# A change to a kernel

A Trainium2 kernel in raw Bass. Each change is traced through the code before it is run; then its result is given, and at the end why.

## The inputs

The reference program's inputs, by name, type and shape:

~~~text
x: float32 [50000, 256]
src: int32 [50000]
dst: int32 [50000]
edge_type_2: int32 [50000]
L0_gnn_W_rel: float32 [2, 256, 256]
L0_gnn_b_rel: float32 [2, 256]
L0_gnn_W_ih: float32 [1024, 256]
L0_gnn_b_ih: float32 [1024]
L0_gnn_b_hh: float32 [1024]
L0_gnn_W1: float32 [128, 256]
L0_gnn_b1: float32 [128]
L0_gnn_W2: float32 [128, 128]
L0_gnn_b2: float32 [128]
L0_gnn_W3: float32 [256, 128]
L0_gnn_b3: float32 [256]
~~~

## The kernel

This version passes the check below. Parts that the changes do not touch are left out, as marked.

~~~python
import concourse.bass as bass
from concourse import mybir
from contextlib import ExitStack
F32 = mybir.dt.float32
F32R = mybir.dt.float32r
F16 = mybir.dt.float16
I32 = mybir.dt.int32
ALU = mybir.AluOpType
ACT = mybir.ActivationFunctionType
P = 128
D = 256
KH = D // P
NODES = 50000
EDGES = 50000
NUM_REL = 2
LN_EPS = 1e-5
BLOCKS = 4
ROWS = 125
COLS = EDGES // BLOCKS // ROWS
PAIR = 2 * P
BLOCK_PAIRS = (ROWS * COLS + 2 * (PAIR - 1)) // PAIR
BLOCK_TILES = 2 * BLOCK_PAIRS
# ... lines 23 to 29 stand in the diff
AGG_PART = AGG_ROWS // P * D
ZERO_REPS = 48
ZERO_W = AGG_PART // ZERO_REPS
assert ZERO_W * ZERO_REPS == AGG_PART
ZERO_DMAS = 6
UNIT = 512
# ... lines 36 to 41 stand in the diff
    def __init__(self, j, u, unroll):
        self.j, self.u, self.unroll = j, u, unroll
# ... lines 44 to 50 left out
    def slot(self, ring):
        assert self.unroll % ring == 0
        return self.u % ring
    def turn(self, ring):
        return self.j * (self.unroll // ring) + self.u // ring
    def within(self, count):
        return not isinstance(self.j, int) or 0 <= self.n < count
def wait_from(eng, sem, value):
    if not isinstance(value, int) or value > 0:
        eng.wait_ge(sem, value)
def run_steps(eng, first, loop_from, loop_to, last, unroll, step):
    for n in range(first, loop_from):
        step(At(0, n, unroll))
    with eng.Fori(loop_from // unroll, loop_to // unroll) as j:
        for u in range(unroll):
            step(At(j, u, unroll))
    for n in range(loop_to, last):
        step(At(0, n, unroll))
def build(nc, x, src, dst, rel, w_rel, b_rel, w_ih, b_ih, b_hh, w1, b1, w2, b2, w3, b3, out):
    ctx = ExitStack()
    with ctx:
        ctx.enter_context(nc.allow_non_contiguous_dma(reason="bias columns, once"))
        def sb(name, shape, dt=F32):
            return ctx.enter_context(nc.sbuf_tensor(name, shape, dt))
        def sem(name):
            return ctx.enter_context(nc.semaphore(name))
# ... lines 77 to 89 stand in the diff
        src_slot = sb("src_slot", [P, TILES], I32)
        dst_slot = sb("dst_slot", [P, TILES])
        pair_rel = sb("pair_rel", [1, PAIRS], I32)
        REL_W = KH * 2 * D
        relT = sb("relT", [P, NUM_REL * REL_W], F16)
        relT_v = relT[:, :].rearrange("p (r k s o) -> p r k s o", r=NUM_REL, k=KH, s=2)
        ihT = sb("ihT", [P, KH, 2, CHUNKS * P], F32R)
# ... lines 97 to 104 stand in the diff
        b1_col = sb("b1_col", [P, 1])
        b2_col = sb("b2_col", [P, 1])
        b3_all = sb("b3_all", [P, D])
        src_ring = sb("src_ring", [P, 4, 2], I32)
        dst_ring = sb("dst_ring", [P, 4, PAIR])
        xg = sb("xg", [P, 4, 2, D])
        stats = sb("stats", [P, 2, 2, 6])
# ... lines 112 to 129 stand in the diff
        def tmp(name, shape, dt=F32):
            return prep_ctx.enter_context(nc.sbuf_tensor(name, shape, dt))
        upper = tmp("upper", [P, P])
        zeros = tmp("zeros", [P, ZERO_W])
        edge_i = tmp("edge_i", [ROWS, 3, BLOCKS, COLS], I32)
# ... lines 135 to 138 left out
        prefix = tmp("prefix", [P, 4 * BLOCKS])
        slot_a = tmp("slot_a", [ROWS, BLOCKS, COLS])
        slot_b = tmp("slot_b", [ROWS, BLOCKS, COLS])
        slot_i = tmp("slot_i", [ROWS, BLOCKS, COLS], I32)
# ... lines 143 to 153 stand in the diff
        ih_nat = tmp("ih_nat", [P, CHUNKS, D])
        w1_nat = tmp("w1_nat", [P, D])
        w2_nat = tmp("w2_nat", [P, RH])
        w3_nat = tmp("w3_nat", [P, KH, RH])
        brel_row = tmp("brel_row", [2, NUM_REL * D])
        brel_hi = tmp("brel_hi", [2, NUM_REL * D], F16)
# ... lines 160 to 180 left out
        edges_in = sem("edges_in")
        weights_in = sem("weights_in")
        consts = sem("consts")
        zero_tile = sem("zero_tile")
        agg_zeroed = sem("agg_zeroed")
# ... lines 186 to 193 stand in the diff
        dst_turned = sem("dst_turned")
        dst_row_ready = sem("dst_row_ready")
# ... lines 196 to 202 left out
        dst_loaded = [sem(f"dst_loaded{i}") for i in range(4)]
        gathered = [sem(f"gathered{i}") for i in range(4)]
        scattered = sem("scattered")
# ... lines 206 to 211 stand in the diff
        normed = sem("normed")
        s_turned = sem("s_turned")
# ... lines 214 to 227 stand in the diff
        agg_loaded = [sem(f"agg_loaded{i}") for i in range(2)]
        x_loaded = [sem(f"x_loaded{i}") for i in range(2)]
# ... lines 230 to 251 left out
        def weight_groups():
# ... lines 253 to 257 left out
            for k in range(KH):
                for part in range(2):
                    cs = range(part * CHUNKS // 2, (part + 1) * CHUNKS // 2)
                    cols = slice(part * half, (part + 1) * half)
# ... lines 262 to 275 left out
        B_T, B_H, B_M, B_G = (bank[0:2], bank[2:4], bank[4:6], bank[6:8])
        N_T, N_C, N_X, N_Y = (bank[0:2], bank[2:5], bank[5], bank[6:8])
        EDGE_RUN = dict(loop_from=8, loop_to=PAIRS - 8, unroll=4)
# ... lines 279 to 285 left out
        def _(sp):
            for i, t in enumerate((src, dst, rel)):
                sp.dma_start(edge_i[:, i, :, :], t.rearrange("(b p c) -> p b c", b=BLOCKS, c=COLS)).then_inc(edges_in, 16)
            for r in range(NUM_REL):
                sp.dma_start(rel_nat[:, r, :, :], w_rel[r, :, :].rearrange("(c p) i -> p c i", p=P)).then_inc(weights_in, 16)
            for c, row in enumerate(CHUNK_ROWS):
                sp.dma_start(ih_nat[:, c, :], w_ih[row:row + P, :]).then_inc(weights_in, 16)
# ... lines 293 to 299 stand in the diff
            sp.dma_start(b1_col[:, :], b1.rearrange("(p c) -> p c", c=1)).then_inc(weights_in, 16)
            sp.dma_start(b2_col[:, :], b2.rearrange("(p c) -> p c", c=1)).then_inc(weights_in, 16)
            sp.dma_start(b3_all[:, :], b3.partition_broadcast(P)).then_inc(weights_in, 16)
            sp.wait_ge(dst_row_ready, 1)
            sp.dma_start(dst_rows.rearrange("(b t) p -> t b p", b=BLOCKS), dst_row_sb[:, :, :]).then_inc(dst_rows_stored, 16)
            sp.wait_ge(src_slots_ready, BLOCKS)
            sp.wait_ge(dst_rows_stored, 16)
            def step(at):
                k = at + 6
                if k.within(PAIRS):
                    wait_from(sp, gathered[k.slot(4)], k.turn(4) * 32)
# ... lines 311 to 317 stand in the diff
            run_steps(sp, -6, last=PAIRS, step=step, **EDGE_RUN)
            sp.wait_ge(scattered, 32 * PAIRS)
            def node_step(at):
                k = at + 2
                if k.within(UNITS):
                    wait_from(sp, a_turned, k.n - 1)
                    sp.dma_start(agg_in[:, k.slot(2), :, :], unit_view(agg, k.n)).then_inc(agg_loaded[k.slot(2)], 16)
                k = at
                if k.within(UNITS):
                    wait_from(sp, xb_ready, k.n - 1)
                    sp.dma_start(x_in[:, k.slot(2), :, :], unit_view(x, k.n)).then_inc(x_loaded[k.slot(2)], 16)
                k = at - 3
                if k.within(UNITS):
                    sp.wait_ge(y_ready, k.n + 1)
                    if isinstance(k.n, int) and k.n == UNITS - 1:
                        sp.wait_ge(stored[(k - 1).slot(2)], 16 * ((k - 1).turn(2) + 1))
                    sp.dma_start(unit_view(out, k.n), y[:, k.slot(2), :, :]).then_inc(stored[k.slot(2)], 16)
            run_steps(sp, -2, last=UNITS + 3, step=node_step, **NODE_RUN)
            for s in range(2):
# ... lines 337 to 344 stand in the diff
                           allow_small_or_imprecise_dtypes=True)
            nc.gpsimd.iota(spare_row[:, :], [[P, 2]], base=NODES, channel_multiplier=1,
                           allow_small_or_imprecise_dtypes=True)
            nc.gpsimd.iota(pair_start[:, :, :], [[0, BLOCKS], [PAIR, BLOCK_PAIRS]], base=0, channel_multiplier=0,
                           allow_small_or_imprecise_dtypes=True)
# ... lines 350 to 355 stand in the diff
                    pool.wait_ge(idx_ready, k.n + 1)
                    pool.wait_ge(summed_ready, k.n + 1)
                    if isinstance(k.n, int) and k.n == 0:
# ... lines 359 to 361 left out
                    for t in range(2):
                        nc.gpsimd.indirect_dma_start(
                            out=agg[:, :],
                            out_offset=bass.IndirectOffsetOnAxis(ap=scatter_idx[:, k.slot(4), t:t + 1], axis=0),
                            in_=summed[:, k.slot(2), t, :], in_offset=None, compute_op=ALU.add).then_inc(scattered, 16)
                k = at + 4
                if k.within(PAIRS):
                    pool.wait_ge(src_loaded[k.slot(4)], 16 * (k.turn(4) + 1))
                    wait_from(pool, normed, k.n - 3)
                    pool.sem_inc(gathers_cleared, 1)
                    for t in range(2):
                        nc.gpsimd.indirect_dma_start(
                            out=xg[:, k.slot(4), t, :], out_offset=None, in_=x[:, :],
# ... lines 375 to 381 stand in the diff
                    pool.wait_ge(x_loaded[k.slot(2)], 16 * (k.turn(2) + 1))
                    wait_from(pool, y_ready, k.n - 1)
                    nc.gpsimd.tensor_tensor(xb[:, k.slot(2), :, :], x_in[:, k.slot(2), :, :],
                                            b3_all[:, :].unsqueeze(1).to_broadcast([P, UT, D]), ALU.add).then_inc(xb_ready, 1)
            run_steps(pool, 1, last=UNITS + 1, step=node_step, **NODE_RUN)
# ... lines 387 to 392 stand in the diff
                act.dma_start(agg_z[:, i * per:(i + 1) * per, :],
                              zeros[:, :].unsqueeze(1).to_broadcast([P, per, ZERO_W])).then_inc(agg_zeroed, 16)
            for g, (_, targets) in enumerate(GROUPS):
                act.wait_ge(w_turned, g + 1)
                for lo, hi, to_hi, _, k in targets:
# ... lines 398 to 439 stand in the diff
                act.wait_ge(chunk_done, k.n * CHUNKS + c + 1)
                col = CHUNK_ROWS[c] // P
                nc.scalar.activation(to[:, half, :], N_C[c % 3][:, :], fn,
                                     bias=gate_b[:, col:col + 1]).then_inc(gate_ready, 1)
# ... lines 444 to 446 left out
            def node_step(at):
# ... lines 448 to 452 left out
                if k.within(UNITS):
                    act.wait_ge(x1_done, k.n + 1)
                    nc.scalar.activation(x1[:, :], N_X[:, :], ACT.Relu, bias=b1_col[:, 0:1]).then_inc(x1_f_ready, 1)
# ... lines 456 to 465 left out
                if k.within(UNITS):
                    act.wait_ge(x2_done, k.n + 1)
                    nc.scalar.activation(x2[:, :], N_X[:, :], ACT.Relu, bias=b2_col[:, 0:1]).then_inc(x2_f_ready, 1)
# ... lines 469 to 473 left out
        def _(dve):
            done = [0]
            def chained(ins):
                done[0] += 1
                ins.then_inc(prep, 1)
                dve.wait_ge(prep, done[0])
            nc.vector.memset(zeros[:, :], 0.0).then_inc(zero_tile, 1)
# ... lines 481 to 488 stand in the diff
                last = nc.vector.tensor_scalar(is_rel[:, r, :, :], rel_f[:, :, :], float(r), None, ALU.is_equal)
            chained(last)
            for r in range(NUM_REL):
                for b in range(BLOCKS):
                    last = nc.vector.tensor_tensor_scan(cum[:, r, b, :], is_rel[:, r, b, :], zeros[0:ROWS, 0:COLS], 0.0,
# ... lines 494 to 511 stand in the diff
            for b in range(BLOCKS):
                nc.vector.tensor_scalar(slot_a[:, b, :], cum[:, 0, b, :], prefix[0:ROWS, b:b + 1],
                                        -1.0 - BLOCK_SLOTS, ALU.add, ALU.add)
# ... lines 515 to 527 left out
            chained(nc.vector.tensor_copy(lane_f[:, :], tile_i[:, :, :].rearrange("p b c -> p (b c)")))
            for g, (_, targets) in enumerate(GROUPS):
                dve.wait_ge(w_hi, g + 1)
# ... lines 531 to 569 stand in the diff
                last = nc.vector.tensor_copy(dst_row_sb[:, b, :], bank[4][0:BLOCK_TILES, b * P:(b + 1) * P])
            last.then_inc(dst_row_ready, 1)
            dve.wait_ge(dst_slots_ready, BLOCKS)
# ... lines 573 to 646 stand in the diff
            def hidden(k, half):
                dve.wait_ge(tcell_ready, k.n * KH + half + 1)
                nc.vector.tensor_tensor(hn[:, half, :], g_o[:, half, :], tcell[:, half, :], ALU.mult).then_inc(hn_f_ready, 1)
# ... lines 650 to 652 left out
            def hidden_lo(k, half):
                dve.wait_ge(hn_hi_ready, k.n * KH + half + 1)
                nc.vector.tensor_tensor(hn_lo[:, k.slot(2), half, :], hn[:, half, :], hn_hi[:, k.slot(2), half, :],
                                        ALU.subtract).then_inc(hn_ready, 1)
            def result(k, part):
                rows = slice(part * UT // 2, (part + 1) * UT // 2)
                if part == 0:
                    dve.wait_ge(y_done, k.n + 1)
                    dve.wait_ge(xb_ready, k.n + 1)
                    wait_from(dve, stored[k.slot(2)], 16 * k.turn(2))
                ins = nc.vector.tensor_tensor(y[:, k.slot(2), rows, :].rearrange("p t d -> p (t d)"), N_Y[part][:, :],
# ... lines 664 to 666 left out
            def node_step(at):
# ... lines 668 to 701 left out
                if k.within(UNITS):
                    dve.wait_ge(x2_hi_ready, k.n + 1)
                    nc.vector.tensor_tensor(x2_lo[:, :], x2[:, :], x2_hi[:, :], ALU.subtract).then_inc(x2_ready, 1)
# ... lines 705 to 709 left out
        def _(pe):
            pe.wait_ge(ident_ready, 1)
            pe.wait_ge(totals_ready, 1)
# ... lines 713 to 737 stand in the diff
                last = nc.tensor.transpose(bank[4][0:BLOCK_TILES, b * P:(b + 1) * P],
                                           dst_slot[:, b * BLOCK_TILES:(b + 1) * BLOCK_TILES], ident[:, :])
            last.then_inc(dst_turned, 1)
            pe.wait_ge(bias_ready, 1)
            pe.wait_ge(pair_rel_ready, 1)
# ... lines 743 to 746 left out
            def step(at):
                k = at
                if k.within(PAIRS):
                    pe.wait_ge(normed, k.n + 1)
# ... lines 751 to 755 left out
                    last.then_inc(s_turned, 1)
                k = at - 1
                if k.within(PAIRS):
                    r = pe.value_load(pair_rel[0:1, bass.ds(k.n, 1)], min_val=0, max_val=1)
# ... lines 760 to 772 stand in the diff
                    r = pe.value_load(pair_rel[0:1, bass.ds(k.n, 1)], min_val=0, max_val=1)
# ... lines 774 to 780 stand in the diff
                            w = [relT[:, bass.ds(r * REL_W + (kk * 2 + s) * D, D)] for s in range(2)]
                            v = [u[:, k.slot(2), c:c + P] for u in (h_hi, h_lo)]
# ... lines 783 to 785 left out
                    last.then_inc(m_done, 1)
                k = at - 3
                if k.within(PAIRS):
                    pe.wait_ge(m_ready, k.n + 1)
                    pe.wait_ge(same_ready, k.n + 1)
# ... lines 791 to 799 stand in the diff
                    last.then_inc(sum_done, 1)
            run_steps(pe, 0, last=PAIRS + 3, step=step, **EDGE_RUN)
            pe.wait_ge(summed_ready, PAIRS)
            def chunk(k, c):
# ... lines 804 to 806 left out
                todo = []
# ... lines 808 to 822 left out
            def mlp1(k):
                pe.wait_ge(hn_ready, (k.n + 1) * KH)
                wait_from(pe, x2_f_ready, k.n)
                todo = []
# ... lines 827 to 833 left out
            def mlp2(k):
                pe.wait_ge(x1_ready, k.n + 1)
                todo = products(([w2T[:, s, :] for s in range(2)], (x1_hi[:, :], x1_lo[:, :])))
# ... lines 837 to 839 left out
            def mlp3(k):
                pe.wait_ge(x2_ready, k.n + 1)
                wait_from(pe, y_ready, k.n)
                for t in range(UT):
                    v = [u[:, t * P:(t + 1) * P] for u in (x2_hi, x2_lo)]
                    todo = products((v, [w3T[:, s, :] for s in range(2)]))
# ... lines 846 to 889 left out
~~~

## The check

Each version is built for the chip and then run in the instruction-level simulator with its race detector on. The run must end, and the outputs must be finite and agree with the reference within bounds. A version can fail by a data race, a semaphore race, a deadlock, NaN or inf, wrong values, a read of memory that it has not written, or a refusal by the build. The simulator fills memory that was never written with NaN and refuses most reads of bytes that still belong to an earlier tile.

## Change 1, to the kernel above

~~~diff
--- before.py
+++ after.py
@@ -23,7 +23,9 @@
 BLOCK_SLOTS = BLOCK_PAIRS * PAIR
 PAIRS = BLOCKS * BLOCK_PAIRS
 TILES = 2 * PAIRS
-NPAY = 4
+NPAY = 2
+BATCH = 10
+BATCHES = COLS // BATCH
 SPARE = 65536.0
 FAR = 1.0e6
 AGG_ROWS = -(-(NODES + PAIR) // P) * P
@@ -36,6 +38,7 @@
 UT = UNIT // P
 UNITS = -(-NODES // UNIT)
 CHUNKS = 6
+WEIGHT_LOADS = 17
 CHUNK_ROWS = [0, 512, 768, 128, 640, 896]
 RH = D // 2
 class At:
@@ -77,13 +80,12 @@
         bank = [ctx.enter_context(nc.psum_tensor(f"bank{i}", [P, 512], F32)) for i in range(8)]
         agg = nc.dram_tensor("agg", (AGG_ROWS, D), F32).ap()
         dst_rows = nc.dram_tensor("dst_rows", (TILES, P), F32).ap()
-        iota16 = sb("iota16", [P, P], F16)
         iotaf = sb("iotaf", [P, P])
         part_id = sb("part_id", [P, 1])
         ident = sb("ident", [P, P])
         ones = sb("ones", [P, P])
-        ones16 = sb("ones16", [2, P], F16)
-        earlier = sb("earlier", [P, 2, P])
+        ones16 = sb("ones16", [P, PAIR], F16)
+        earlier = sb("earlier", [P, 3, P], F16)
         spare_row = sb("spare_row", [P, 2])
         pair_start = sb("pair_start", [1, BLOCKS, BLOCK_PAIRS])
         eps = sb("eps", [P, 1])
@@ -97,8 +99,7 @@
         w1T = sb("w1T", [P, 2, KH * RH], F16)
         w2T = sb("w2T", [P, 2, RH], F16)
         w3T = sb("w3T", [P, 2, D], F16)
-        brel_col = sb("brel_col", [P, NUM_REL * KH])
-        brel_parts = sb("brel_parts", [2, NUM_REL * D], F16)
+        brel_parts = sb("brel_parts", [P, NUM_REL * D], F16)
         bih_col = sb("bih_col", [P, 8])
         bhh_col = sb("bhh_col", [P, 8])
         gate_b = sb("gate_b", [P, 8])
@@ -112,18 +113,19 @@
         mean_var = sb("mean_var", [P, 4, 2, 2])
         std = sb("std", [P, 2, 2])
         rstd = sb("rstd", [P, 2, 2])
+        shift = sb("shift", [P, 2, 2])
         xn = sb("xn", [P, 2, 2, D])
         s_hi = sb("s_hi", [P, 2, KH * PAIR], F16)
         s_lo = sb("s_lo", [P, 2, KH * PAIR], F16)
-        h_f = sb("h_f", [P, 2, KH * PAIR])
         h_hi = sb("h_hi", [P, 2, KH * PAIR], F16)
         h_lo = sb("h_lo", [P, 2, KH * PAIR], F16)
         m_hi = sb("m_hi", [P, 2, 2 * D], F16)
         m_lo = sb("m_lo", [P, 2, 2 * D], F16)
-        same_a = sb("same_a", [P, 2, P], F16)
-        same_b = sb("same_b", [P, 2, PAIR], F16)
-        before_tmp = sb("before_tmp", [P, 2, P + PAIR], F16)
+        same = sb("same", [P, 2, 3, P], F16)
+        same_before = sb("same_before", [P, 2, 3, P], F16)
+        count_tmp = sb("count_tmp", [P, 2, 3, P], F16)
         before = sb("before", [P, 4, 2])
+        idx_f = sb("idx_f", [P, 4, 2])
         scatter_idx = sb("scatter_idx", [P, 4, 2], I32)
         summed = sb("summed", [P, 2, 2, D])
         prep_ctx = ExitStack()
@@ -143,11 +145,10 @@
         tile_i = tmp("tile_i", [ROWS, BLOCKS, COLS], I32)
         tile_f = tmp("tile_f", [ROWS, BLOCKS * COLS])
         lane_f = tmp("lane_f", [ROWS, BLOCKS * COLS])
-        pay_i = tmp("pay_i", [ROWS, NPAY, BLOCKS * COLS], I32)
         pay_f = tmp("pay_f", [ROWS, NPAY, BLOCKS * COLS])
-        hot_lane = tmp("hot_lane", [ROWS, 4, P], F16)
-        hot_tile = tmp("hot_tile", [ROWS, 4, NPAY, BLOCK_TILES], F16)
-        dst_raw = tmp("dst_raw", [P, BLOCKS, BLOCK_TILES])
+        hot_lane = tmp("hot_lane", [ROWS, 2, BATCH, P])
+        hot_is = tmp("hot_is", [ROWS, 2, BATCH, BLOCK_TILES])
+        hot_tile = tmp("hot_tile", [ROWS, 2, BATCH, NPAY, BLOCK_TILES])
         dst_mark = tmp("dst_mark", [P, BLOCKS, BLOCK_TILES])
         dst_row_sb = tmp("dst_row_sb", [BLOCK_TILES, BLOCKS, P])
         rel_nat = tmp("rel_nat", [P, NUM_REL, KH, D])
@@ -186,8 +187,12 @@
         prep = sem("prep")
         totals_ready = sem("totals_ready")
         prefix_ready = sem("prefix_ready")
-        hot_ready = sem("hot_ready")
+        prefix_read = sem("prefix_read")
+        hot_is_ready = sem("hot_is_ready")
+        hot_src_ready = sem("hot_src_ready")
+        hot_dst_ready = sem("hot_dst_ready")
         hot_used = sem("hot_used")
+        block_placed = sem("block_placed")
         pair_rel_ready = sem("pair_rel_ready")
         src_slots_ready = sem("src_slots_ready")
         dst_slots_ready = sem("dst_slots_ready")
@@ -206,6 +211,7 @@
         gathers_cleared = sem("gathers_cleared")
         scatters_cleared = sem("scatters_cleared")
         stats_ready = sem("stats_ready")
+        shift_ready = sem("shift_ready")
         var_ready = sem("var_ready")
         std_ready = sem("std_ready")
         rstd_ready = sem("rstd_ready")
@@ -214,14 +220,15 @@
         s_hi_ready = sem("s_hi_ready")
         s_ready = sem("s_ready")
         h_done = sem("h_done")
-        h_f_ready = sem("h_f_ready")
         h_hi_ready = sem("h_hi_ready")
         h_ready = sem("h_ready")
         m_done = sem("m_done")
         m_hi_ready = sem("m_hi_ready")
         m_ready = sem("m_ready")
         same_ready = sem("same_ready")
+        same_before_ready = sem("same_before_ready")
         before_ready = sem("before_ready")
+        idx_f_ready = sem("idx_f_ready")
         idx_ready = sem("idx_ready")
         sum_done = sem("sum_done")
         summed_ready = sem("summed_ready")
@@ -293,7 +300,6 @@
             sp.dma_start(w1_nat[:, :], w1).then_inc(weights_in, 16)
             sp.dma_start(w2_nat[:, :], w2).then_inc(weights_in, 16)
             sp.dma_start(w3_nat[:, :, :], w3.rearrange("(c p) i -> p c i", p=P)).then_inc(weights_in, 16)
-            sp.dma_start(brel_col[:, :], b_rel.rearrange("r (m p) -> p (r m)", p=P)).then_inc(weights_in, 16)
             sp.dma_start(brel_row[:, :], b_rel.rearrange("r d -> (r d)").partition_broadcast(2)).then_inc(weights_in, 16)
             sp.dma_start(bih_col[:, :], b_ih.rearrange("(c p) -> p c", p=P)).then_inc(weights_in, 16)
             sp.dma_start(bhh_col[:, :], b_hh.rearrange("(c p) -> p c", p=P)).then_inc(weights_in, 16)
@@ -311,7 +317,7 @@
                     sp.dma_start(src_ring[:, k.slot(4), :], src_slot[:, bass.ds(k.n * 2, 2)]).then_inc(src_loaded[k.slot(4)], 16)
                 k = at
                 if k.within(PAIRS):
-                    wait_from(sp, before_ready, k.n - 3)
+                    wait_from(sp, same_ready, k.n - 3)
                     sp.dma_start(dst_ring[:, k.slot(4), :],
                                  dst_rows[bass.ds(k.n * 2, 2), :].rearrange("t p -> (t p)").partition_broadcast(P)
                                  ).then_inc(dst_loaded[k.slot(4)], 16)
@@ -337,8 +343,6 @@
                 sp.wait_ge(stored[s], 16 * len(range(s, UNITS, 2)))
         @block.gpsimd
         def _(pool):
-            nc.gpsimd.iota(iota16[:, :], [[1, P]], base=0, channel_multiplier=0,
-                           allow_small_or_imprecise_dtypes=True)
             nc.gpsimd.iota(iotaf[:, :], [[1, P]], base=0, channel_multiplier=0,
                            allow_small_or_imprecise_dtypes=True)
             nc.gpsimd.iota(part_id[:, :], [[1, 1]], base=0, channel_multiplier=1,
@@ -350,6 +354,17 @@
             nc.gpsimd.memset(ones[:, :], 1.0)
             nc.gpsimd.memset(ones16[:, :], 1.0)
             nc.gpsimd.memset(eps[:, :], LN_EPS).then_inc(consts, 1)
+            def times_dst(n, q):
+                pool.wait_ge(hot_is_ready, n + 1)
+                wait_from(pool, hot_used, n - 1)
+                nc.gpsimd.tensor_tensor(hot_tile[:, q, :, 1, :], hot_is[:, q, :, :],
+                                        pay_f[:, 1, bass.ds(n * BATCH, BATCH)].unsqueeze(2).to_broadcast(
+                                            [ROWS, BATCH, BLOCK_TILES]), ALU.mult).then_inc(hot_dst_ready, 1)
+            times_dst(0, 0)
+            times_dst(1, 1)
+            with pool.Fori(1, BLOCKS * BATCHES // 2) as g:
+                for q in range(2):
+                    times_dst(g * 2 + q, q)
             def step(at):
                 k = at - 4
                 if k.within(PAIRS):
@@ -375,7 +390,7 @@
                             in_offset=bass.IndirectOffsetOnAxis(ap=src_ring[:, k.slot(4), t:t + 1], axis=0)
                         ).then_inc(gathered[k.slot(4)], 16)
             run_steps(pool, -4, last=PAIRS + 4, step=step, **EDGE_RUN)
-            pool.wait_ge(weights_in, 16 * 18)
+            pool.wait_ge(weights_in, 16 * WEIGHT_LOADS)
             def node_step(at):
                 k = at - 1
                 if k.within(UNITS):
@@ -387,6 +402,8 @@
         @block.scalar
         def _(act):
             act.wait_ge(zero_tile, 1)
+            act.wait_ge(edges_in, 48)
+            act.wait_ge(weights_in, 16 * WEIGHT_LOADS)
             agg_z = agg.rearrange("(p r) d -> p (r d)", p=P).rearrange("p (n w) -> p n w", w=ZERO_W)
             per = ZERO_REPS // ZERO_DMAS
             for i in range(ZERO_DMAS):
@@ -398,42 +415,45 @@
                     last = nc.scalar.copy(to_hi, part_view(W_BANK[g], lo, hi, k))
                 last.then_inc(w_hi, 1)
             act.wait_ge(consts, 1)
-            act.wait_ge(pair_rel_ready, 1)
-            act.wait_ge(weights_in, 16 * 18)
             def step(at):
                 k = at + 1
+                if k.within(PAIRS):
+                    act.wait_ge(shift_ready, k.n + 1)
+                    for t in range(2):
+                        last = nc.scalar.activation(xn[:, k.slot(2), t, :], xg[:, k.slot(4), t, :], ACT.Identity,
+                                                    bias=shift[:, k.slot(2), t:t + 1], scale=rstd[:, k.slot(2), t:t + 1])
+                    last.then_inc(normed, 1)
+                k = at
+                if k.within(PAIRS):
+                    act.wait_ge(s_turned, k.n + 1)
+                    nc.scalar.activation(s_hi[:, k.slot(2), :], B_T[k.slot(2)][:, :], ACT.Relu).then_inc(s_hi_ready, 1)
+                k = at - 1
+                if k.within(PAIRS):
+                    act.wait_ge(h_done, k.n + 1)
+                    nc.scalar.activation(h_hi[:, k.slot(2), :], B_H[k.slot(2)][:, :], ACT.Relu).then_inc(h_hi_ready, 1)
+                k = at - 2
+                if k.within(PAIRS):
+                    act.wait_ge(m_done, k.n + 1)
+                    nc.scalar.activation(m_hi[:, k.slot(2), :], B_M[k.slot(2)][:, :], ACT.Relu).then_inc(m_hi_ready, 1)
+                k = at + 2
                 if k.within(PAIRS):
                     act.wait_ge(var_ready, k.n + 1)
                     nc.scalar.activation(std[:, k.slot(2), :], mean_var[:, k.slot(4), :, 1], ACT.Sqrt,
                                          bias=eps[:, 0:1]).then_inc(std_ready, 1)
-                k = at
-                if k.within(PAIRS):
-                    act.wait_ge(s_turned, k.n + 1)
-                    nc.scalar.activation(s_hi[:, k.slot(2), :], B_T[k.slot(2)][:, :], ACT.Relu).then_inc(s_hi_ready, 1)
-                k = at - 1
-                if k.within(PAIRS):
-                    r = act.value_load(pair_rel[0:1, bass.ds(k.n, 1)], min_val=0, max_val=1)
-                    act.wait_ge(h_done, k.n + 1)
-                    for m in range(KH):
-                        last = nc.scalar.activation(h_f[:, k.slot(2), m * PAIR:(m + 1) * PAIR],
-                                                    B_H[k.slot(2)][:, m * PAIR:(m + 1) * PAIR], ACT.Relu,
-                                                    bias=brel_col[:, bass.ds(r * KH + m, 1)])
-                    last.then_inc(h_f_ready, 1)
-                k = at - 2
-                if k.within(PAIRS):
-                    act.wait_ge(m_done, k.n + 1)
-                    nc.scalar.activation(m_hi[:, k.slot(2), :], B_M[k.slot(2)][:, :], ACT.Relu).then_inc(m_hi_ready, 1)
-                k = at - 1
-                if k.within(PAIRS):
-                    act.wait_ge(h_f_ready, k.n + 1)
-                    nc.scalar.copy(h_hi[:, k.slot(2), :], h_f[:, k.slot(2), :]).then_inc(h_hi_ready, 1)
                 k = at - 3
                 if k.within(PAIRS):
                     act.wait_ge(sum_done, k.n + 1)
                     wait_from(act, scattered, (k.n - 1) * 32)
                     nc.scalar.copy(summed[:, k.slot(2), :, :].rearrange("p t d -> p (t d)"),
                                    B_G[k.slot(2)][:, :]).then_inc(summed_ready, 1)
-            run_steps(act, -1, last=PAIRS + 3, step=step, **EDGE_RUN)
+                k = at - 2
+                if k.within(PAIRS):
+                    act.wait_ge(same_before_ready, k.n + 1)
+                    nc.scalar.activation(count_tmp[:, k.slot(2), 0, :], same_before[:, k.slot(2), 0, :], ACT.Copy,
+                                         accum_out=before[:, k.slot(4), 0:1])
+                    nc.scalar.activation(count_tmp[:, k.slot(2), 1:3, :], same_before[:, k.slot(2), 1:3, :], ACT.Copy,
+                                         accum_out=before[:, k.slot(4), 1:2]).then_inc(before_ready, 1)
+            run_steps(act, -2, last=PAIRS + 3, step=step, **EDGE_RUN)
             def gate(k, c):
                 half = c // 3
                 to, fn = ((g_i, ACT.Sigmoid), (g_g, ACT.Tanh), (g_o, ACT.Sigmoid))[c % 3]
@@ -481,8 +501,10 @@
             dve.wait_ge(consts, 1)
             nc.vector.tensor_scalar(ident[:, :], iotaf[:, :], part_id[:, 0:1], None, ALU.is_equal)
             nc.vector.tensor_scalar(upper[:, :], iotaf[:, :], part_id[:, 0:1], None, ALU.is_gt).then_inc(ident_ready, 1)
-            nc.vector.memset(earlier[:, 0, :], SPARE)
-            nc.vector.tensor_scalar(earlier[:, 1, :], iotaf[:, :], part_id[:, 0:1], SPARE, ALU.is_lt, ALU.mult)
+            nc.vector.memset(earlier[:, 1, :], 1.0)
+            for tile in (0, 2):
+                nc.vector.tensor_scalar(earlier[:, tile, :], iotaf[:, :], part_id[:, 0:1], None, ALU.is_lt)
+            nc.vector.memset(brel_parts[:, :], 0.0)
             dve.wait_ge(edges_in, 48)
             chained(nc.vector.tensor_copy(rel_f[:, :, :], edge_i[:, 2, :, :]))
             for r in range(NUM_REL):
@@ -494,18 +516,11 @@
                                                         ALU.add, ALU.add)
             chained(last)
             nc.vector.tensor_copy(row_total[:, :].rearrange("p (r b) -> p r b", r=2), cum[:, :, :, COLS - 1]).then_inc(totals_ready, 1)
-            nc.vector.tensor_scalar(pay_i[:, 0, :], edge_i[:, 0, :, :].rearrange("p b c -> p (b c)"), 8, None,
-                                    ALU.arith_shift_right)
-            nc.vector.tensor_scalar(pay_i[:, 1, :], edge_i[:, 0, :, :].rearrange("p b c -> p (b c)"), 255, None,
-                                    ALU.bitwise_and)
-            chained(nc.vector.tensor_scalar(tile_i[:, :, :], edge_i[:, 1, :, :], 1.0, None, ALU.add))
-            nc.vector.tensor_scalar(pay_i[:, 2, :], tile_i[:, :, :].rearrange("p b c -> p (b c)"), 8, None,
-                                    ALU.arith_shift_right)
-            chained(nc.vector.tensor_scalar(pay_i[:, 3, :], tile_i[:, :, :].rearrange("p b c -> p (b c)"), 255, None,
-                                            ALU.bitwise_and))
-            nc.vector.tensor_copy(pay_f[:, :, :], pay_i[:, :, :])
+            nc.vector.tensor_copy(pay_f[:, 0, :], edge_i[:, 0, :, :].rearrange("p b c -> p (b c)"))
+            nc.vector.tensor_scalar(pay_f[:, 1, :], edge_i[:, 1, :, :].rearrange("p b c -> p (b c)"), 1.0, None, ALU.add)
             dve.wait_ge(prefix_ready, 1)
-            chained(nc.vector.tensor_copy(prefix[:, :], bank[0][:, 0:4 * BLOCKS]))
+            nc.vector.tensor_copy(prefix[:, :], bank[0][:, 0:4 * BLOCKS]).then_inc(prefix_read, 1)
+            dve.wait_ge(prefix_read, 1)
             nc.vector.tensor_tensor(pair_rel[:, :].rearrange("p (b q) -> p b q", b=BLOCKS), pair_start[:, :, :],
                                     prefix[0:1, 2 * BLOCKS:3 * BLOCKS].unsqueeze(2).to_broadcast([1, BLOCKS, BLOCK_PAIRS]),
                                     ALU.is_ge).then_inc(pair_rel_ready, 1)
@@ -531,39 +546,47 @@
                 for lo, hi, to_hi, to_lo, k in targets:
                     last = nc.vector.tensor_tensor(to_lo, part_view(W_BANK[g], lo, hi, k), plain(to_hi), ALU.subtract)
                 last.then_inc(w_lo, 1)
-            dve.wait_ge(weights_in, 16 * 18)
+            dve.wait_ge(weights_in, 16 * WEIGHT_LOADS)
             nc.vector.tensor_tensor(gate_b[:, :], bih_col[:, :], bhh_col[:, :], ALU.add)
             chained(nc.vector.tensor_copy(brel_hi[:, :], brel_row[:, :]))
-            chained(nc.vector.tensor_tensor(brel_parts[:, :], brel_row[:, :], brel_hi[:, :], ALU.subtract))
+            chained(nc.vector.tensor_tensor(brel_parts[0:2, :], brel_row[:, :], brel_hi[:, :], ALU.subtract))
             nc.vector.tensor_copy(brel_parts[0:1, :], brel_hi[0:1, :]).then_inc(bias_ready, 1)
-            def hot_column(b, j, q):
-                col = b * COLS + j
-                wait_from(dve, hot_used, col - 3)
-                nc.vector.tensor_scalar(hot_lane[:, q, :], iota16[0:ROWS, :], lane_f[:, bass.ds(col, 1)], None, ALU.is_equal)
-                for n in range(NPAY):
-                    last = nc.vector.tensor_scalar(hot_tile[:, q, n, :], iota16[0:ROWS, 0:BLOCK_TILES],
-                                                   tile_f[:, bass.ds(col, 1)], pay_f[:, n, bass.ds(col, 1)],
-                                                   ALU.is_equal, ALU.mult)
-                last.then_inc(hot_ready, 1)
+            def wide(ap, width):
+                return ap.unsqueeze(2).to_broadcast([ROWS, BATCH, width])
+            def is_tile(n, q):
+                wait_from(dve, hot_dst_ready, n - 1)
+                nc.vector.tensor_tensor(hot_is[:, q, :, :],
+                                        iotaf[0:ROWS, 0:BLOCK_TILES].unsqueeze(1).to_broadcast([ROWS, BATCH, BLOCK_TILES]),
+                                        wide(tile_f[:, bass.ds(n * BATCH, BATCH)], BLOCK_TILES),
+                                        ALU.is_equal).then_inc(hot_is_ready, 1)
+            def times_src(n, q):
+                dve.wait_ge(hot_is_ready, n + 1)
+                wait_from(dve, hot_used, n - 1)
+                nc.vector.tensor_tensor(hot_tile[:, q, :, 0, :], hot_is[:, q, :, :],
+                                        wide(pay_f[:, 0, bass.ds(n * BATCH, BATCH)], BLOCK_TILES), ALU.mult)
+                nc.vector.tensor_tensor(hot_lane[:, q, :, :], iotaf[0:ROWS, :].unsqueeze(1).to_broadcast([ROWS, BATCH, P]),
+                                        wide(lane_f[:, bass.ds(n * BATCH, BATCH)], P),
+                                        ALU.is_equal).then_inc(hot_src_ready, 1)
+            is_tile(0, 0)
             for b in range(BLOCKS):
-                for j in range(4):
-                    hot_column(b, j, j)
-                with dve.Fori(1, COLS // 4 - 1) as g:
-                    for q in range(4):
-                        hot_column(b, g * 4 + q, q)
-                for j in range(COLS - 4, COLS):
-                    hot_column(b, j, j % 4)
-                dve.wait_ge(hot_used, (b + 1) * COLS)
+                first = b * BATCHES
+                for n in range(first, first + 2):
+                    is_tile(n + 1, (n + 1) % 2)
+                    times_src(n, n % 2)
+                with dve.Fori(first // 2 + 1, first // 2 + BATCHES // 2 - 1) as g:
+                    for q in range(2):
+                        is_tile(g * 2 + q + 1, (q + 1) % 2)
+                        times_src(g * 2 + q, q)
+                for n in range(first + BATCHES - 2, first + BATCHES):
+                    if n + 1 < BLOCKS * BATCHES:
+                        is_tile(n + 1, (n + 1) % 2)
+                    times_src(n, n % 2)
+                dve.wait_ge(block_placed, b + 1)
                 cols = slice(b * BLOCK_TILES, (b + 1) * BLOCK_TILES)
-                byte = [bank[b][:, n * BLOCK_TILES:(n + 1) * BLOCK_TILES] for n in range(NPAY)]
-                nc.vector.tensor_copy(dst_mark[:, b, :], byte[1])
-                chained(nc.vector.tensor_copy(dst_raw[:, b, :], byte[3]))
-                nc.vector.scalar_tensor_tensor(out=src_slot[:, cols], in0=byte[0], scalar=256.0, in1=dst_mark[:, b, :],
-                                               op0=ALU.mult, op1=ALU.add).then_inc(src_slots_ready, 1)
-                chained(nc.vector.scalar_tensor_tensor(out=dst_raw[:, b, :], in0=byte[2], scalar=256.0,
-                                                       in1=dst_raw[:, b, :], op0=ALU.mult, op1=ALU.add))
-                chained(nc.vector.tensor_scalar(dst_mark[:, b, :], dst_raw[:, b, :], 0.0, FAR, ALU.is_equal, ALU.mult))
-                nc.vector.scalar_tensor_tensor(out=dst_slot[:, cols], in0=dst_raw[:, b, :], scalar=-1.0,
+                nc.vector.tensor_copy(src_slot[:, cols], bank[b][:, 0:BLOCK_TILES]).then_inc(src_slots_ready, 1)
+                to = bank[b][:, BLOCK_TILES:2 * BLOCK_TILES]
+                chained(nc.vector.tensor_scalar(dst_mark[:, b, :], to, 0.0, FAR, ALU.is_equal, ALU.mult))
+                nc.vector.scalar_tensor_tensor(out=dst_slot[:, cols], in0=to, scalar=-1.0,
                                                in1=dst_mark[:, b, :], op0=ALU.add, op1=ALU.add).then_inc(dst_slots_ready, 1)
             dve.wait_ge(dst_turned, 1)
             for b in range(BLOCKS):
@@ -573,74 +596,72 @@
             def step(at):
                 k = at + 2
                 if k.within(PAIRS):
+                    dve.wait_ge(stats_ready, k.n + 1)
+                k = at
+                if k.within(PAIRS):
+                    dve.wait_ge(s_hi_ready, k.n + 1)
+                    nc.vector.scalar_tensor_tensor(out=s_lo[:, k.slot(2), :], in0=B_T[k.slot(2)][:, :], scalar=0.0,
+                                                   in1=s_hi[:, k.slot(2), :], op0=ALU.max,
+                                                   op1=ALU.subtract).then_inc(s_ready, 1)
+                k = at + 2
+                if k.within(PAIRS):
+                    for t in range(2):
+                        last = nc.vector.bn_aggr(mean_var[:, k.slot(4), t, :], stats[:, k.slot(2), t, :])
+                    last.then_inc(var_ready, 1)
+                k = at - 2
+                if k.within(PAIRS):
+                    dve.wait_ge(dst_loaded[k.slot(4)], 16 * (k.turn(4) + 1))
+                    if not at.within(PAIRS):
+                        dve.wait_ge(sum_done, k.n - 1)
+                    nc.vector.tensor_scalar(same[:, k.slot(2), 0, :], dst_ring[:, k.slot(4), 0:P],
+                                            dst_slot[:, bass.ds(k.n * 2, 1)], None, ALU.is_equal)
+                    nc.vector.tensor_scalar(same[:, k.slot(2), 1:3, :].rearrange("p a b -> p (a b)"), dst_ring[:, k.slot(4), :],
+                                            dst_slot[:, bass.ds(k.n * 2 + 1, 1)], None, ALU.is_equal).then_inc(same_ready, 1)
+                k = at - 3
+                if k.within(PAIRS):
+                    dve.wait_ge(before_ready, k.n + 1)
+                    nc.vector.scalar_tensor_tensor(out=idx_f[:, k.slot(4), :], in0=before[:, k.slot(4), :], scalar=SPARE,
+                                                   in1=dst_slot[:, bass.ds(k.n * 2, 2)], op0=ALU.mult,
+                                                   op1=ALU.add).then_inc(idx_f_ready, 1)
+                k = at - 1
+                if k.within(PAIRS):
+                    dve.wait_ge(h_hi_ready, k.n + 1)
+                    nc.vector.scalar_tensor_tensor(out=h_lo[:, k.slot(2), :], in0=B_H[k.slot(2)][:, :], scalar=0.0,
+                                                   in1=h_hi[:, k.slot(2), :], op0=ALU.max,
+                                                   op1=ALU.subtract).then_inc(h_ready, 1)
+                k = at - 2
+                if k.within(PAIRS):
+                    dve.wait_ge(same_ready, k.n + 1)
+                    nc.vector.tensor_tensor(same_before[:, k.slot(2), :, :].rearrange("p a b -> p (a b)"),
+                                            same[:, k.slot(2), :, :].rearrange("p a b -> p (a b)"),
+                                            earlier[:, :, :].rearrange("p a b -> p (a b)"),
+                                            ALU.mult).then_inc(same_before_ready, 1)
+                    dve.wait_ge(m_hi_ready, k.n + 1)
+                    nc.vector.scalar_tensor_tensor(out=m_lo[:, k.slot(2), :], in0=B_M[k.slot(2)][:, :], scalar=0.0,
+                                                   in1=m_hi[:, k.slot(2), :], op0=ALU.max,
+                                                   op1=ALU.subtract).then_inc(m_ready, 1)
+                k = at + 2
+                if k.within(PAIRS):
+                    dve.wait_ge(std_ready, k.n + 1)
+                    nc.vector.reciprocal(rstd[:, k.slot(2), :], std[:, k.slot(2), :]).then_inc(rstd_ready, 1)
+                k = at + 3
+                if k.within(PAIRS):
                     dve.wait_ge(gathered[k.slot(4)], 32 * (k.turn(4) + 1))
                     for t in range(2):
                         last = nc.vector.bn_stats(stats[:, k.slot(2), t, :], xg[:, k.slot(4), t, :])
                     last.then_inc(stats_ready, 1)
-                k = at
-                if k.within(PAIRS):
-                    dve.wait_ge(s_hi_ready, k.n + 1)
-                    nc.vector.scalar_tensor_tensor(out=s_lo[:, k.slot(2), :], in0=B_T[k.slot(2)][:, :], scalar=0.0,
-                                                   in1=s_hi[:, k.slot(2), :], op0=ALU.max,
-                                                   op1=ALU.subtract).then_inc(s_ready, 1)
-                k = at + 1
-                if k.within(PAIRS):
-                    dve.wait_ge(std_ready, k.n + 1)
-                    if (k + 1).within(PAIRS):
-                        dve.wait_ge(stats_ready, k.n + 2)
-                    nc.vector.reciprocal(rstd[:, k.slot(2), :], std[:, k.slot(2), :]).then_inc(rstd_ready, 1)
                 k = at + 2
                 if k.within(PAIRS):
-                    if isinstance(k.n, int) and k.n == 0:
-                        dve.wait_ge(stats_ready, 1)
-                    for t in range(2):
-                        last = nc.vector.bn_aggr(mean_var[:, k.slot(4), t, :], stats[:, k.slot(2), t, :])
-                    last.then_inc(var_ready, 1)
-                k = at + 1
-                if k.within(PAIRS):
                     dve.wait_ge(rstd_ready, k.n + 1)
-                    for t in range(2):
-                        last = nc.vector.tensor_scalar(xn[:, k.slot(2), t, :], xg[:, k.slot(4), t, :],
-                                                       mean_var[:, k.slot(4), t, 0:1], rstd[:, k.slot(2), t:t + 1],
-                                                       ALU.subtract, ALU.mult)
-                    last.then_inc(normed, 1)
-                k = at - 2
-                if k.within(PAIRS):
-                    dve.wait_ge(dst_loaded[k.slot(4)], 16 * (k.turn(4) + 1))
-                    if not at.within(PAIRS):
-                        dve.wait_ge(sum_done, k.n - 1)
-                    nc.vector.tensor_scalar(same_a[:, k.slot(2), :], dst_ring[:, k.slot(4), 0:P],
-                                            dst_slot[:, bass.ds(k.n * 2, 1)], None, ALU.is_equal)
-                    nc.vector.tensor_scalar(same_b[:, k.slot(2), :], dst_ring[:, k.slot(4), :],
-                                            dst_slot[:, bass.ds(k.n * 2 + 1, 1)], None, ALU.is_equal).then_inc(same_ready, 1)
-                    dve.wait_ge(m_hi_ready, k.n + 1)
-                    nc.vector.scalar_tensor_tensor(out=m_lo[:, k.slot(2), :], in0=B_M[k.slot(2)][:, :], scalar=0.0,
-                                                   in1=m_hi[:, k.slot(2), :], op0=ALU.max,
-                                                   op1=ALU.subtract).then_inc(m_ready, 1)
-                k = at - 1
-                if k.within(PAIRS):
-                    dve.wait_ge(h_hi_ready, k.n + 1)
-                    nc.vector.tensor_tensor(h_lo[:, k.slot(2), :], h_f[:, k.slot(2), :], h_hi[:, k.slot(2), :],
-                                            ALU.subtract).then_inc(h_ready, 1)
-                k = at - 2
-                if k.within(PAIRS):
-                    nc.vector.scalar_tensor_tensor(out=before_tmp[:, k.slot(2), 0:P], in0=dst_ring[:, k.slot(4), 0:P],
-                                                   scalar=dst_slot[:, bass.ds(k.n * 2, 1)], in1=earlier[:, 1, :],
-                                                   op0=ALU.is_equal, op1=ALU.mult, accum_out=before[:, k.slot(4), 0:1])
-                    nc.vector.scalar_tensor_tensor(out=before_tmp[:, k.slot(2), P:P + PAIR], in0=dst_ring[:, k.slot(4), :],
-                                                   scalar=dst_slot[:, bass.ds(k.n * 2 + 1, 1)],
-                                                   in1=earlier[:, :, :].rearrange("p a b -> p (a b)"),
-                                                   op0=ALU.is_equal, op1=ALU.mult,
-                                                   accum_out=before[:, k.slot(4), 1:2]).then_inc(before_ready, 1)
+                    nc.vector.scalar_tensor_tensor(out=shift[:, k.slot(2), :], in0=mean_var[:, k.slot(4), :, 0], scalar=-1.0,
+                                                   in1=rstd[:, k.slot(2), :], op0=ALU.mult,
+                                                   op1=ALU.mult).then_inc(shift_ready, 1)
                 k = at - 3
                 if k.within(PAIRS):
-                    dve.wait_ge(before_ready, k.n + 1)
-                    for t in range(2):
-                        last = nc.vector.tensor_scalar(scatter_idx[:, k.slot(4), t:t + 1], before[:, k.slot(4), t:t + 1],
-                                                       dst_slot[:, bass.ds(k.n * 2 + t, 1)], spare_row[:, t:t + 1],
-                                                       ALU.add, ALU.min)
-                    last.then_inc(idx_ready, 1)
-            run_steps(dve, -2, last=PAIRS + 3, step=step, **EDGE_RUN)
+                    dve.wait_ge(idx_f_ready, k.n + 1)
+                    nc.vector.tensor_tensor(scatter_idx[:, k.slot(4), :], idx_f[:, k.slot(4), :], spare_row[:, :],
+                                            ALU.min).then_inc(idx_ready, 1)
+            run_steps(dve, -3, last=PAIRS + 3, step=step, **EDGE_RUN)
             def cell_of(k, half):
                 dve.wait_ge(gate_ready, k.n * CHUNKS + half * 3 + 2)
                 nc.vector.tensor_tensor(cell[:, half, :], g_i[:, half, :], g_g[:, half, :], ALU.mult).then_inc(cell_ready, 1)
@@ -713,25 +734,30 @@
             nc.tensor.matmul(bank[0][:, 0:2 * BLOCKS], upper[0:ROWS, :], row_total[:, :], start=True, stop=True)
             nc.tensor.matmul(bank[0][:, 2 * BLOCKS:4 * BLOCKS], ones[0:ROWS, :], row_total[:, :],
                              start=True, stop=True).then_inc(prefix_ready, 1)
-            pe.wait_ge(weights_in, 16 * 18)
+            pe.wait_ge(weights_in, 16 * WEIGHT_LOADS)
             for g, (blocks, _) in enumerate(GROUPS):
                 wait_from(pe, w_lo, g - 3)
                 for i, w in enumerate(blocks):
                     last = nc.tensor.transpose(W_BANK[g][:, i * P:(i + 1) * P], w, ident[:, :])
                 last.then_inc(w_turned, 1)
-            def place_column(b, j, q, start, stop):
-                pe.wait_ge(hot_ready, b * COLS + j + 1)
-                nc.tensor.matmul(bank[b][:, 0:NPAY * BLOCK_TILES], hot_lane[:, q, :],
-                                 hot_tile[:, q, :, :].rearrange("p n t -> p (n t)"),
-                                 start=start, stop=stop).then_inc(hot_used, 1)
+            def place(n, b, q):
+                pe.wait_ge(hot_src_ready, n + 1)
+                pe.wait_ge(hot_dst_ready, n + 1)
+                for c in range(BATCH):
+                    last = nc.tensor.matmul(bank[b][:, 0:NPAY * BLOCK_TILES], hot_lane[:, q, c, :],
+                                            hot_tile[:, q, c, :, :].rearrange("p n t -> p (n t)"), start=False, stop=False)
+                last.then_inc(hot_used, 1)
+            def clear(b, start):
+                return nc.tensor.matmul(bank[b][:, 0:NPAY * BLOCK_TILES], zeros[:, 0:P],
+                                        zeros[:, 0:NPAY * BLOCK_TILES], start=start, stop=not start)
+            pe.wait_ge(zero_tile, 1)
+            pe.wait_ge(prefix_read, 1)
             for b in range(BLOCKS):
-                for j in range(4):
-                    place_column(b, j, j, j == 0, False)
-                with pe.Fori(1, COLS // 4 - 1) as g:
-                    for q in range(4):
-                        place_column(b, g * 4 + q, q, False, False)
-                for j in range(COLS - 4, COLS):
-                    place_column(b, j, j % 4, False, j == COLS - 1)
+                clear(b, True)
+                with pe.Fori(b * BATCHES // 2, (b + 1) * BATCHES // 2) as g:
+                    for q in range(2):
+                        place(g * 2 + q, b, q)
+                clear(b, False).then_inc(block_placed, 1)
             pe.wait_ge(w_lo, len(GROUPS))
             pe.wait_ge(dst_slots_ready, BLOCKS)
             for b in range(BLOCKS):
@@ -760,13 +786,14 @@
                     pe.wait_ge(s_ready, k.n + 1)
                     for m in range(KH):
                         ps = B_H[k.slot(2)][:, m * PAIR:(m + 1) * PAIR]
+                        nc.tensor.matmul(ps, brel_parts[:, bass.ds(r * D + m * P, P)], ones16[:, :], start=True, stop=False)
                         todo = []
                         for kk in range(KH):
                             w = [relT[:, bass.ds(r * REL_W + (kk * 2 + s) * D + m * P, P)] for s in range(2)]
                             v = [t[:, k.slot(2), kk * PAIR:(kk + 1) * PAIR] for t in (s_hi, s_lo)]
                             todo += products((w, v))
                         for i, (lhs, rhs) in enumerate(todo):
-                            last = nc.tensor.matmul(ps, lhs, rhs, start=i == 0, stop=i == len(todo) - 1)
+                            last = nc.tensor.matmul(ps, lhs, rhs, start=False, stop=i == len(todo) - 1)
                     last.then_inc(h_done, 1)
                 k = at - 2
                 if k.within(PAIRS):
@@ -774,7 +801,7 @@
                     pe.wait_ge(h_ready, k.n + 1)
                     for t in range(2):
                         ps = B_M[k.slot(2)][:, t * D:(t + 1) * D]
-                        nc.tensor.matmul(ps, ones16[:, :], brel_parts[:, bass.ds(r * D, D)], start=True, stop=False)
+                        nc.tensor.matmul(ps, ones16[:, 0:P], brel_parts[:, bass.ds(r * D, D)], start=True, stop=False)
                         todo = []
                         for kk in range(KH):
                             c = kk * PAIR + t * P
@@ -791,9 +818,9 @@
                     wait_from(pe, summed_ready, k.n - 1)
                     s = k.slot(2)
                     for ps, todo in (
-                        (B_G[s][:, 0:D], [(same_a[:, s, :], m[:, s, 0:D]) for m in (m_hi, m_lo)]
-                         + [(same_b[:, s, 0:P], m[:, s, D:2 * D]) for m in (m_hi, m_lo)]),
-                        (B_G[s][:, D:2 * D], [(same_b[:, s, P:PAIR], m[:, s, D:2 * D]) for m in (m_hi, m_lo)]),
+                        (B_G[s][:, 0:D], [(same[:, s, 0, :], m[:, s, 0:D]) for m in (m_hi, m_lo)]
+                         + [(same[:, s, 1, :], m[:, s, D:2 * D]) for m in (m_hi, m_lo)]),
+                        (B_G[s][:, D:2 * D], [(same[:, s, 2, :], m[:, s, D:2 * D]) for m in (m_hi, m_lo)]),
                     ):
                         for i, (lhs, rhs) in enumerate(todo):
                             last = nc.tensor.matmul(ps, lhs, rhs, start=i == 0, stop=i == len(todo) - 1)
~~~

### Trace

1. Hunks in order.
- Constants: `NPAY = 2`, `BATCH = 10`, `BATCHES = 10`, `WEIGHT_LOADS = 17`.
- `ones16` becomes [128, 256], `brel_parts` [128, 512], `earlier` [128, 3, 128] F16. New: `shift`, `same`, `same_before`, `count_tmp`, `idx_f`, `hot_is`. `hot_lane` and `hot_tile` become fp32 and batched.
- Semaphores: new `prefix_read`, `hot_is_ready`, `hot_src_ready`, `hot_dst_ready`, `block_placed`, `shift_ready`, `same_before_ready`, `idx_f_ready`.
- SP: the `brel_col` load goes; the `dst_ring` refill waits on `same_ready`.
- Pool: new `times_dst`.
- ACT: two waits before zeroing `agg`; now writes `xn` and `before`; starts at -2.
- DVE: fp32 payloads, batched one-hot build, edge step reordered, starts at -3.
- PE: `place`/`clear` on banks 0 to 3; bias matmul into `B_H`; `same` in the sum.

2. Counts. `COLS` = 100, `BLOCK_PAIRS` = 13010 // 256 = 50, `BLOCK_TILES` = 100, `PAIRS` = 200, 40 batches. Loads on `weights_in`: 2 + 6 + w1, w2, w3 + `brel_row`, `bih_col`, `bhh_col` + b1, b2, b3 = 17, so 272 is the full count.

3. SBUF space per partition. Prep growth: `hot_lane` 2·10·128·4 = 10240 B (was 1024), `hot_is` 8000, `hot_tile` 16000 (was 3200). Removed: `pay_i` 6400, `pay_f` 3200, `dst_raw` 1600. Net about +18.8 KB; `h_f` frees 4096. Lines 135 to 180 are partly left out, so the total cannot be formed.

4. One-hot pipeline, slot n % 2. DVE order: `is_tile(0)`, `is_tile(1)`, `times_src(0)`, `is_tile(2)`, and so on. Does `is_tile(2)` overwrite `hot_is[:, 0]` too early? It waits `hot_dst_ready >= 1`, so Pool's `times_dst(0)` is complete, and `times_src(0)` precedes it on the strict FIFO DVE queue. `times_src(2)` and `times_dst(2)` both wait `hot_used >= 1`, raised by the last matmul of `place(0)`; matmuls complete in program order. In block 0 the loop runs g = 1..3 (n = 2..7), the tail 8, 9; block 3 ends at n = 39 with no `is_tile(40)`. Pool runs 0, 1, then g = 1..19, n = 2..39. Pool and DVE write disjoint planes 1 and 0 of `hot_tile`. Pool reads `pay_f[:, 1]`, written on DVE before several `chained` waits and before `is_tile(0)` raises `hot_is_ready`. No cycle: `is_tile(n+1)` needs only `times_dst(n-1)`, which needs `place(n-3)`.

5. PSUM banks 0 to 3. `clear(b, True)` writes zeros over 128 partitions × 200 columns with `start=True`, so the `start=False` matmuls accumulate on set bits. Bank 0 is cleared only after `pe.wait_ge(prefix_read, 1)`. `zeros` is [128, `ZERO_W`]: `AGG_ROWS` = 50304, `AGG_PART` = 393·256 = 100608, `ZERO_W` = 2096, wide enough for 200. DVE reads `bank[b]` after `block_placed >= b+1`, while PE works in bank b+1. `W_BANK` is left out. Both placement operands are fp32; each output gets one nonzero term of at most 50000. An empty slot gives `to` = 0 and `dst_slot` = FAR − 1.

6. `stats` ring of 2. At step `at`, `bn_aggr` of k = at+2 reads slot at%2 after `stats_ready >= at+3`, raised by `bn_stats` in step at−1. `bn_stats` of at+3 writes the other slot; its last reader, `bn_aggr(at+1)`, completed before `std_ready` was met in step at−1. First trip: at = −3 runs only `bn_stats(0)`, which then feeds at = −2.

7. `std`, `rstd`, `shift`, `xn`. ACT `std(at+2)` overwrites the slot read by `reciprocal(at)`; ACT has passed `shift_ready >= at+2`, which follows `rstd_ready`. DVE `reciprocal(at+2)` and `shift(at+2)` overwrite slots read by ACT `xn(at)`; `std_ready >= at+3` comes from ACT step `at`, after `xn(at)` in step at−1 on the FIFO ACT queue. ACT `xn(at+1)` overwrites the slot PE transposed for at−1; ACT passed `s_turned >= at` in its previous step. The value is x·rstd − mean·rstd, as before. Deadlock question at at = −2: DVE raises `var_ready` 1, ACT raises `std_ready` 1, DVE raises `shift_ready` 1, and ACT step −1 proceeds. `xg` reuse is held by `normed`, now raised by ACT after DVE's `bn_stats` through `shift_ready`.

8. `h_hi`, `h_lo`, `B_H`. DVE reads `B_H` after `h_hi_ready`, so ACT and DVE never share the bank. PE rewrites the slot for k+2 in step k+3, after `pe.wait_ge(h_ready, k+1)` in step k+2. ACT `h_hi(k)` waits `h_done >= k+1`; PE issued `m(k−2)` one step earlier than `h(k)`, so that reader is complete. The bias matmul takes rows 0 and 1 of `brel_parts` (hi, lo), rows 2 to 127 zeroed by the memset, times ones. The m = 1 `start=True` clears the bank's bits only after group m = 0 has ended. The memset precedes the `[0:2]` write by several `chained` waits, and PE waits `bias_ready`.

9. `same`, `same_before`, `before`. DVE `same(k)` in step k+2 overwrites what PE `sum(k−2)` read in PE step k+1; `s_hi_ready >= k+3` follows PE step k+2's transpose, and the tail uses `sum_done >= k−1`. The `dst_ring` refill for k waits `same_ready >= k−3`, and `same` is now its only reader. `same_before(k)` overwrites the slot ACT read for k−2; `idx_f(k−1)` earlier in the same step waits `before_ready >= k`. ACT `before(k)` overwrites slot k−4, read by `idx_f(k−4)` in DVE step k−1, ahead of `same_before_ready >= k+1`. The flat `earlier` is (lt, ones, lt), matching (a, b-first, b-second). `count_tmp` slot k%2 is rewritten by ACT two steps later; the waits between (`same_before_ready >= k+1` via `before_ready >= k`) order it. The ACT page describes the accumulator output as adding fp32 results along the free dimension; whether each instruction starts from zero and sums both dims of the `1:3` view, the Trainium skill does not say. Counts are at most 255, and count·65536 + dst is clipped by `min` with `spare_row`.

10. `idx_f`, `scatter_idx`. `idx_f_ready` orders the same-engine read. `scatter_idx(k)` is written in DVE step k+3 over slot k−4, read by scatter k−4. ACT `summed(k−2)` in step k+1 waits `scattered >= (k−3)·32`, which covers scatters 0..k−4. DVE step k+3 has passed `s_hi_ready >= k+4` from ACT step k+3; in the tail, `before_ready >= k+1` comes from ACT step k+2, also later. The wait on `scattered` still gates only the same counts as before, and the Pool guard at lines 359 to 361 is left out.

11. Removed waits. ACT drops `pair_rel_ready` together with its `value_load`, and its `weights_in` wait moves to the top. Those waits depend only on SP loads issued unconditionally.

12. Weighing. No step reached a certain fault. Open points are the SBUF total, the ACT accumulator on a two-dim view, and the broadcast operand on GpSimd. The riskiest new access is DVE rewriting `hot_is[:, q]` while Pool reads it, closed by `wait_from(dve, hot_dst_ready, n - 1)`. Next is the `rstd`/`shift` reuse, closed through `std_ready`. The forecast is a pass, with a race on an indirectly ordered ring or a build refusal as the remaining risks.

Verdict before the run: it passes the check (chance of passing: 62 in 100).

### Result

The version failed with a data race.

~~~text
RaceCondition: Single-core race (core 0)
WRITE(hot_is) without proper synchronization with prior op READ(hot_is) which is DVE instruction #54, but this WRITE is only synchronized with DVE instructions through #52.
Prior Instruction I-1631 : DVE TensorTensor wait:S[hot_is_ready]>=1 out=[dt.float32@hot_tile_set:[[4000, 125], [200, 10], [1, 100]]] in=[dt.float32@hot_is_set:[[2000, 125], [1, 1000]], dt.float32@pay_f_set:[[800, 125], [1, 10], [0, 100]]] op=AluOpType.mult 
Current Instruction I-1634 : DVE TensorTensor wait:S[hot_dst_ready]>=1 out=[dt.float32@hot_is_set:[[2000, 125], [1, 1000]]] in=[dt.float32@iotaf_set:[[128, 125], [0, 10], [1, 100]], dt.float32@tile_f_set+20:[[400, 125], [1, 10], [0, 100]]] op=AluOpType.is_equal  update:S[hot_is_ready]++1
~~~

## Trying a fix

Current I-1634 is `is_tile(2, 0)`: it waits `hot_dst_ready >= 1` and writes slot 0 of `hot_is`. Prior I-1631, DVE #54, is the first product in `times_src(0, 0)`, which reads that slot. `hot_dst_ready` is raised by Pool's `times_dst(0, 0)`, which waited only for `hot_is_ready >= 1`, from `is_tile(0, 0)`. So the wait reaches DVE #52, evidently that write, and not #54. The lone wait on `hot_dst_ready`, added by the change, sets it off: Pool's read is covered, the DVE read is left to queue order. A repair must put completion of `times_src(n - 2)` before `is_tile(n)`. `hot_src_ready`, raised by its second instruction, already counts that. The printed edge rings have such returns through PE or ACT, or their own waits.

~~~diff
--- before.py
+++ after.py
@@ -556,4 +556,5 @@
             def is_tile(n, q):
                 wait_from(dve, hot_dst_ready, n - 1)
+                wait_from(dve, hot_src_ready, n - 1)
                 nc.vector.tensor_tensor(hot_is[:, q, :, :],
                                         iotaf[0:ROWS, 0:BLOCK_TILES].unsqueeze(1).to_broadcast([ROWS, BATCH, BLOCK_TILES]),
~~~

Count n - 1 on `hot_src_ready` means `times_src(n - 2)` has completed, the last DVE reader of the slot. It is always issued before `is_tile(n)`, also across loop and block edges, and needs only `place(n - 4)`, so no cycle appears. For n = 0 and 1 no wait is emitted. No memory is added. The race came early, so the edge pipeline is untested; a hidden race there, or the ACT accumulator on the two-dim view, remains the main risk. A pass is more likely than not. Chance of passing: 72 in 100.

The patched version passed the check.

The run confirms that the added wait closes the reported race and that no later race, deadlock or value fault stops this check; it was not run on a chip. The patch cures the fault as the check defines it and undoes nothing of the change. The wait is on the second instruction of `times_src(n - 2)`, its `hot_lane` write, which stands after the read on the same queue. The printed code shows no other place to mend.

## Why change 1 failed

The rule that decides the case shows in the message: on VectorE, a write after a read on the same engine counts as ordered only where a wait leads back to that read or to a later compute instruction on its queue, or where an explicit drain stands between. Queue position alone earns nothing, even with a `hot_lane` instruction in between.

The kernel before the change had no `hot_is`. Its DVE wrote `hot_lane` and `hot_tile` straight from constants and columns, PE alone read them back, and `wait_from(dve, hot_used, col - 3)` covered that reader.

Harm on a chip is not settled (not run). The Trainium skill, "VectorE: DVE Perf Modes", reports stale data for a same-engine read-after-write with no wait, and says that one intervening DVE op removes it. The hazard here is a write after a read, so that measurement does not decide it.

The trace in hindsight. Step 4 asked the right question and closed it wrongly: "`times_src(0)` precedes it on the strict FIFO DVE queue". It treated queue order as proof that the read had finished.

The printed code showed the gap. Every wait in `is_tile` led through Pool, and `hot_src_ready`, raised just after the DVE read, was waited on only by PE in `place`.

Step 12 holds for the Pool reader that it names: "closed by `wait_from(dve, hot_dst_ready, n - 1)`". It leaves out the DVE reader, `times_src`, so the open access was not among the risks it weighed. The counts, loop ranges and byte sums of steps 2 to 5 recount correctly. The trace named no second fault, and its open points (SBUF total, ACT accumulator, GpSimd broadcast) did not stop the patched version in the check.

To carry over. When a raw Bass change adds a buffer that is rewritten, or changes its readers or waits, list every reader, including those on the writer's own engine. Follow the rewriting instruction's waits back until a semaphore increment on each read, or, for a compute read, on a later compute instruction of that read's engine, is reached, or, for a compute read on the writer's own engine, put an explicit drain between; for two VectorE instructions queue position alone does not satisfy this race detector.
